# A change to a kernel

A Trainium2 kernel in raw Bass. Each change is traced through the code before it is run; then its result is given, and at the end why.

## The inputs

From the reference program:

~~~python
kernel_name = 'mk_xattn_ffn_d2_seqx_r8_35ece4'
~~~

The reference program's inputs, by name, type and shape:

~~~text
x: float32 [16, 128, 128]
ctx_1024: float32 [16, 120, 128]
L0_xattn_Wq: float32 [128, 128]
L0_xattn_bq: float32 [128]
L0_xattn_Wk: float32 [128, 128]
L0_xattn_bk: float32 [128]
L0_xattn_Wv: float32 [128, 128]
L0_xattn_bv: float32 [128]
L0_xattn_Wo: float32 [128, 128]
L0_xattn_bo: float32 [128]
L0_xattn_w1: float32 [64, 3]
L0_xattn_b1: float32 [64]
L0_xattn_w2: float32 [64, 64]
L0_xattn_b2: float32 [64]
L0_xattn_w3: float32 [1, 64]
L0_xattn_b3: float32 [1]
L0_ffn_norm_scale: float32 [128]
L0_ffn_w_router: float32 [8, 128]
L0_ffn_w_up: float32 [8, 512, 128]
L0_ffn_w_down: float32 [8, 128, 256]
L1_xattn_Wq: float32 [8, 128, 128]
L1_xattn_bq: float32 [8, 128]
L1_xattn_Wk: float32 [8, 128, 128]
L1_xattn_bk: float32 [8, 128]
L1_xattn_Wv: float32 [8, 128, 128]
L1_xattn_bv: float32 [8, 128]
L1_xattn_Wc: float32 [128, 1024]
L1_xattn_bc: float32 [128]
L1_ffn_router_w: float32 [128, 8]
L1_ffn_router_b: float32 [8]
L1_ffn_W1: float32 [8, 128, 64]
L1_ffn_b1: float32 [8, 64]
L1_ffn_W2: float32 [8, 64, 128]
L1_ffn_b2: float32 [8, 128]
~~~

## The kernel

This version passes the check below. Parts that the changes do not touch are left out, as marked.

~~~python
import math
from contextlib import ExitStack
import numpy as np
import concourse.bass as bass
from concourse import mybir
F32 = mybir.dt.float32
BF16 = mybir.dt.bfloat16
U32 = mybir.dt.uint32
ALU = mybir.AluOpType
ACT = mybir.ActivationFunctionType
AX_X = mybir.AxisListType.X
P = 128
NB, LQ, LK, D = 16, 128, 120, 128
H0, DK0 = 16, 8
DH0 = 64
NE = 8
HID0 = 256
H1, E1 = 8, 128
K1, DILATIONS = 64, (1, 2, 4, 8)
F1 = 64
LOG_T_MIN, LOG_T_MAX = math.log(0.1), math.log(10.0)
LN_EPS, RMS_EPS = 1e-5, 1e-6
NEG = -1.0e9
BH = NB * H0
X_GROUPS = 4
HALF0 = H0 // 2
UP_TILES = 2 * HID0 // P
DN_TILES = HID0 // P
H1_TILES = NE * F1 // P
def shape_constants():
    ident = np.eye(P, dtype=np.float32)
    part = np.arange(P)[:, None]
    headmask = (part // DK0 == np.arange(H0)[None, :]).astype(np.float32)
    mask = np.full((LQ, len(DILATIONS), LK), NEG, np.float64)
    for n, dil in enumerate(DILATIONS):
        count = np.zeros((LQ, LK))
# ... lines 37 to 42 left out
    iota = np.tile(np.arange(NE, dtype=np.float32), (P, 1))
# ... lines 44 to 46 left out
    expert_rows = ((part % NE)[:, :, None] == (2 * np.arange(H1_TILES)[:, None] + np.arange(P)[None, :] // F1)[None]
                   ).astype(np.float32)
    cols, at, parts = {}, 0, []
# ... lines 50 to 55 left out
    return cols, np.ascontiguousarray(np.concatenate(parts, axis=1))
def software_pipeline(eng, stages, n=NB, peel=4):
    assert all(lag <= peel - 2 for lag, _ in stages) and (n - peel) % 2 == 0
    def step(b, parity):
        for lag, stage in stages:
            if not isinstance(b, int) or 0 <= b - lag < n:
                stage(b - lag, (parity - lag) % 2)
    for b in range(peel):
        step(b, b % 2)
    with eng.Fori(0, (n - peel) // 2) as i:
        for parity in range(2):
            step(i * 2 + (peel + parity), parity)
    for b in range(n, n + peel):
        step(b, b % 2)
def reused(eng, sem, b, per=1):
    if not isinstance(b, int) or b >= 2:
        eng.wait_ge(sem, (b - 1) * per)
def build(nc, cols, t, out):
    with ExitStack() as ctx:
        def sb(name, shape, dt=F32):
            return ctx.enter_context(nc.sbuf_tensor(name, shape, dt))[:]
        def sem(name):
            return ctx.enter_context(nc.semaphore(name))
        psum = ctx.enter_context(nc.psum_tensor("psum", [P, 8, 512], F32))
        BANK_KEEP, BANK_TAIL = 7, 6
        cst = sb("cst", [P, cols["window"][1]])
        ident = cst[:, slice(*cols["ident"])]
        headmask = cst[:, slice(*cols["headmask"])]
# ... lines 84 to 86 left out
        sel = cst[:, slice(*cols["sel"])].rearrange("p (c q) -> p c q", c=3)
        x = sb("x", [P, NB, D])
        ctxT = sb("ctxT", [P, NB, LK])
        qT = sb("qT", [P, NB, LQ])
        kT = sb("kT", [P, NB, LK])
        v0 = sb("v0", [LK, NB, D])
        xT = sb("xT", [P, NB, LQ])
        gate = sb("gate", [P, NB, NE])
        bnout = sb("bnout", [P, BH, 6])
        rowneg = sb("rowneg", [P, BH])
        negmax = sb("negmax", [P, 2, H0])
        qsum = sb("qsum", [P, NB])
        ksum = sb("ksum", [P, NB])
        invt = sb("invt", [P, BH])
        invtT = sb("invtT", [P, NB])
        small = sb("small", [P, 8, BH])
        ones = sb("ones", [P, P])
        onesb = sb("onesb", [P, LK], BF16)
        w4T = sb("w4T", [P, 4, D])
        upT = sb("upT", [P, NE * UP_TILES, P])
        dnT = sb("dnT", [P, NE * DN_TILES, D])
# ... lines 108 to 115 left out
        uvec = sb("uvec", [P, H1])
# ... lines 117 to 137 left out
        mv = sb("mv", [P, 2, 2])
        rstd = sb("rstd", [P, 2, 4])
        mean0 = sb("mean0", [P, NB, 2])
        rstd0 = sb("rstd0", [P, NB])
        xn = sb("xn", [P, 2, D])
        xnT = sb("xnT", [P, 2, LQ])
        work = sb("work", [P, 13312])
        def area(at, n):
            return work[:, at:at + n]
        W_UP, W_DN, W_L1, W_C = 2048, 6144, 8192, 11264
        upN = area(W_UP, 4096).rearrange("p (t d) -> p t d", d=D)
        dnN = area(W_DN, 2048).rearrange("p (e h) -> p e h", e=NE)
        l1N = area(W_L1, 3072).rearrange("p (w h d) -> p w h d", w=3, h=H1)
        wcN = area(W_C, 1024).rearrange("p (h e) -> p h e", h=H1)
        wcT = area(W_C + 1024, 1024).rearrange("p (h o) -> p h o", h=H1)
        wa = sb("wa", [P, 8688])
        kexp = wa[:, 0:3840].rearrange("p (z h k) -> p z h k", z=2, h=H0)
        prob = wa[:, 3840:7680].rearrange("p (z h k) -> p z h k", z=2, h=H0)
        craw = wa[0:LK, 7680:7936].rearrange("p (z d) -> p z d", z=2)
        xc = wa[:, 7936:8432].rearrange("p (z c) -> p z c", z=2)
        qs = wa[:, 8432:8688].rearrange("p (z q) -> p z q", z=2)
        mrow = wa[:, 0:H0 * LQ].bitcast(BF16).rearrange("p (z c) -> p z c", z=2)
# ... lines 160 to 163 left out
        ktS = area(8192, 240).rearrange("p (z k) -> p z k", z=2)
        qsc = area(8432, 256).rearrange("p (z q) -> p z q", z=2)
        rden = area(8688, 256).rearrange("p (z q) -> p z q", z=2)
        oT = area(8944, 256).rearrange("p (z q) -> p z q", z=2)
        xr = area(9200, 256).rearrange("p (z d) -> p z d", z=2)
        mparts = sb("mparts", [P, 2, 2, LQ], BF16)
        silu = area(0, 512).rearrange("p (z c) -> p z c", z=2)
        hT = area(512, 512).rearrange("p (z c) -> p z c", z=2)
        q2 = area(1024, 2048).rearrange("p (z h q) -> p z h q", z=2, h=H1)
        s1 = area(3072, 1920).rearrange("p (z h k) -> p z h k", z=2, h=H1)
        e1 = area(4992, 1920).rearrange("p (z h k) -> p z h k", z=2, h=H1)
        a1 = area(6912, 1920).rearrange("p (z h k) -> p z h k", z=2, h=H1)
        a1T = area(8832, 2048)[0:LK].rearrange("p (z h q) -> p z h q", z=2, h=H1)
        vw = area(10880, 2048)[0:LK].rearrange("p (z h d) -> p z h d", z=2, h=H1)
        cS = area(12928, 240).rearrange("p (z k) -> p z k", z=2)
        d8 = sb("d8", [P, 2, 6, H1])
        h1 = wa[:, 0:1024].rearrange("p (z m q) -> p z m q", z=2, m=H1_TILES)
        gm = wa[:, 1024:1280].rearrange("p (z d) -> p z d", z=2)
        yacc = wa[:, 1280:1536].rearrange("p (z d) -> p z d", z=2)
        hg = wa[:, 1536:2560].rearrange("p (z m q) -> p z m q", z=2, m=H1_TILES)
        expert_rows = wa[:, 4096:4608].rearrange("p (m c) -> p m c", m=H1_TILES)
        lg = small[:, 1, 0:P].rearrange("p (b e) -> p b e", b=NB)
        mx8 = small[:, 1, P:2 * P].rearrange("p (b e) -> p b e", b=NB)
        ix8 = sb("ix8", [P, NB, 8], U32)
        rt = sb("rt", [P, 6, NB])
        u1s = small[:, 2, 0:P].rearrange("p (b h) -> p b h", b=NB)
        oh = small[:, 0, :].rearrange("p (j b e) -> p j b e", j=2, b=NB)
        mscratch = nc.dram_tensor("mscratch", (2, NB, H0, LQ), BF16, kind="Internal").ap()
        def banks(a, n, parts=P):
            return psum[0:parts, a:a + n, :]
        keep = psum[:, BANK_KEEP, :]
        logits0 = keep[:, 0:128].rearrange("p (b e) -> p b e", b=NB)
        u1 = keep[:, 128:256].rearrange("p (b e) -> p b e", b=NB)
# ... lines 197 to 203 left out
        wt_ps, wt_act, wt_dve = sem("wt_ps"), sem("wt_act"), sem("wt_dve")
        f_dve, f_pe, mlp_pe, mlp_act, temp_dve, l1_pe, l1_dve = (
            sem(n) for n in ("f_dve", "f_pe", "mlp_pe", "mlp_act", "temp_dve", "l1_pe", "l1_dve"))
# ... lines 207 to 212 left out
        b_kt, b_v, b_qsc, b_qexp, b_s, b_exp, b_od, b_rden, b_oT, b_y, b_x1, b_x = (
            sem("b_" + n) for n in ("kt", "v", "qsc", "qexp", "s", "exp", "od", "rden", "oT", "y", "x1", "x"))
        tails = {ph: {n: sem(f"{ph}t_{n}") for n in ("bn", "ag", "pool", "r", "xn", "xr", "tp", "ev", "lg", "keep")}
                 for ph in "bcd"}
        mrow_zero = sem("mrow_zero")
        r_dve, r_act, gates_set = sem("r_dve"), sem("r_act"), sem("gates_set")
        c_up, c_silu, c_h, c_dn, c_acc = (sem("c_" + n) for n in ("up", "silu", "h", "dn", "acc"))
        d_cs, d_q, d_q2, d_s, d_sm, d_max, d_mu, d_sh, d_exp, d_rs, d_a, d_tp, d_aT, d_vwp, d_vw, d_y, d_x = (
            sem("d_" + n) for n in ("cs", "q", "q2", "s", "sm", "max", "mu", "sh", "exp", "rs", "a", "tp",
                                    "aT", "vwp", "vw", "y", "x"))
        d_u = sem("d_u")
        e_gt, e_gts, e_h, e_g, e_gm, e_gps, e_hg, e_y, e_acc = (
            sem("e_" + n) for n in ("gt", "gts", "h", "g", "gm", "gps", "hg", "y", "acc"))
        e_out = [sem("e_out0"), sem("e_out1")]
        N_FIRST, N_W, N_LATE = 13, 15, 8 + NB
# ... lines 228 to 328 left out
        WC_GROUPS = range(12, 14)
        N_GROUPS = 18
        RING_W = 4
        ACT_GROUPS = 9
        def weight_copies(ns, eng, groups):
            for g in groups:
                eng.wait_ge(wt_ps, g + 1)
                src = psum[:, g % RING_W, :].rearrange("p (i d) -> p i d", d=D)
                if g < ACT_GROUPS:
                    ns.copy(weight_groups()[g][0], src).then_inc(wt_act, 1)
                else:
                    ns.tensor_copy(weight_groups()[g][0], src).then_inc(wt_dve, 1)
        def group_copied(eng, g):
            if g < ACT_GROUPS:
                eng.wait_ge(wt_act, g + 1)
            else:
                eng.wait_ge(wt_dve, g - ACT_GROUPS + 1)
        T_CLIPPED, T_SCALED, T_PARTS = 2, 3, 7
        R_DIFF, R_COUNT = 4, 13
        @block.scalar
        def _(act):
            for g in range(X_GROUPS):
                act.dma_start(x[:, 4 * g:4 * g + 4, :], t["x"][4 * g:4 * g + 4].rearrange("b t d -> t b d")
                              ).then_inc(ld_x[g], 16)
            act.wait_ge(ld_first, 16 * N_FIRST)
            def a_project(b, z):
# ... lines 355 to 357 left out
                nc.scalar.activation(qs[:, z, :], psum[:, 1, 0:LQ], ACT.Identity, bias=bq0,
                                     accum_out=qsum[:, bass.ds(b, 1)]).then_inc(a_q, 1)
                nc.scalar.activation(kT[:, b, :], psum[:, 1, LQ:LQ + LK], ACT.Identity, bias=bk0,
                                     accum_out=ksum[:, bass.ds(b, 1)]).then_inc(a_k, 1)
            def a_turned(b, z):
                act.wait_ge(a_tps, b + 1)
                reused(act, a_qkv, b)
                reused(act, a_ctx, b)
                nc.scalar.copy(xc[:, z, :], psum[:, 0, 0:LQ + LK]).then_inc(a_xc, 1)
            def a_values(b, z):
                act.wait_ge(a_qkv, b + 1)
                nc.scalar.copy(v0[:, b, :], psum[0:LK, 2, 0:D]).then_inc(a_v, 1)
            def a_softmax(half):
                def run(b, z):
                    act.wait_ge(a_neg, b * 2 + half + 1)
                    if half == 0:
                        reused(act, a_bn, b, 2)
                    for h in range(HALF0):
                        hh = half * HALF0 + h
                        e = nc.scalar.activation(
                            prob[:, z, hh, :], psum[:, 3 + 2 * half + h // 4, (h % 4) * LK:(h % 4 + 1) * LK],
                            ACT.Exp, bias=negmax[:, z, hh:hh + 1])
                    e.then_inc(a_exp, 1)
# ... lines 381 to 394 left out
            for half in range(2):
                act.dma_start(mscratch[:, 8 * half:8 * half + 8].rearrange("c b h q -> (b h) c q"),
                              mparts[:, half, :, :]).then_inc(m_store, 16)
            def b_softmax(half):
                def run(b, z):
                    act.wait_ge(b_s, b * 2 + half + 1)
                    if half == 0:
                        reused(act, b_od, b)
                    nc.scalar.activation(
                        probT[:, z, half * HALF0:(half + 1) * HALF0, :].rearrange("p h q -> p (h q)"),
                        psum[0:LK, 2 * half:2 * half + 2, :].rearrange("p a c -> p (a c)"), ACT.Exp
                    ).then_inc(b_exp, 1)
                return run
            def tail_evict(ph):
                s = tails[ph]
                def run(b, z):
                    act.wait_ge(s["tp"], b + 1)
                    reused(act, s["keep"], b)
                    reused(act, s["lg"], b)
                    if ph == "b":
                        nc.scalar.mul(xnT[:, z, :], tail_ps, nscale).then_inc(s["ev"], 1)
                    else:
                        nc.scalar.copy(xnT[:, z, :], tail_ps).then_inc(s["ev"], 1)
                return run
            software_pipeline(act, [(5, tail_evict("b")), (1, b_softmax(0)), (1, b_softmax(1))], peel=8)
            def route_exp(n):
                act.wait_ge(r_dve, R_DIFF + n * R_COUNT)
                nc.scalar.activation(rt[:, 1, :], rt[:, 0, :], ACT.Exp).then_inc(r_act, 1)
            route_exp(0)
            def c_gates(experts):
                def run(b, z):
                    for e in experts:
                        act.wait_ge(c_up, b * NE + e + 1)
                        nc.scalar.activation(silu[:, e % 2, :], psum[:, e % 2, HID0:2 * HID0], ACT.Silu
                                             ).then_inc(c_silu, 1)
                return run
            software_pipeline(act, [(0, c_gates([0])), (3, tail_evict("c")), (0, c_gates(range(1, NE)))], peel=6)
            def d_vw_copy(b, z):
                act.wait_ge(d_vwp, b + 1)
                reused(act, d_y, b)
                nc.scalar.copy(vw[:, z].rearrange("p h d -> p (h d)"),
                               psum[0:LK, 4:6, :].rearrange("p a c -> p (a c)")).then_inc(d_vw, 1)
            def d_softmax(b, z):
# ... lines 438 to 458 left out
        def _(pool):
# ... lines 460 to 492 left out
            def tail_rstd(ph):
                s, per = tails[ph], 6 if ph == "b" else 2
                def run(b, z):
                    pool.wait_ge(s["ag"], b + 1)
                    reused(pool, s["xr" if ph == "b" else "xn"], b)
                    r = [rstd[:, z, i:i + 1] for i in range(4)]
                    var = mv[:, z, 1:2]
                    nc.gpsimd.tensor_tensor(r[0], var, eps[:, 1:2], ALU.add).then_inc(s["pool"], 1)
                    pool.wait_ge(s["pool"], b * per + 1)
                    nc.gpsimd.tensor_tensor(r[1], r[0], half_power, ALU.pow).then_inc(s["pool"], 1)
                    if ph == "b":
                        pool.wait_ge(s["pool"], b * per + 2)
                        nc.gpsimd.tensor_tensor(r[2], r[1], r[1], ALU.mult).then_inc(s["pool"], 1)
                        pool.wait_ge(s["pool"], b * per + 3)
                        nc.gpsimd.tensor_tensor(r[0], r[2], var, ALU.mult).then_inc(s["pool"], 1)
                        pool.wait_ge(s["pool"], b * per + 4)
                        nc.gpsimd.tensor_tensor(r[2], r[0], eps[:, 2:3], ALU.add).then_inc(s["pool"], 1)
                        pool.wait_ge(s["pool"], b * per + 5)
                        nc.gpsimd.tensor_tensor(r[3], r[2], half_power, ALU.pow).then_inc(s["pool"], 1)
                return run
            def tail_keep(ph):
                s = tails[ph]
                def run(b, z):
                    pool.wait_ge(s["ev"], b + 1)
                    nc.gpsimd.tensor_copy(xT[:, b, :], xnT[:, z, :]).then_inc(s["keep"], 1)
                return run
            def b_stage(b, z):
                reused(pool, b_s, b, 2)
                nc.gpsimd.tensor_copy(ktS[:, z, :], kT[:, b, :]).then_inc(b_kt, 1)
                reused(pool, b_od, b)
                nc.gpsimd.tensor_copy(
                    vpad[:, z].rearrange("p g (i c) -> p g i c", c=40)[:, :, :, 0:DK0],
                    v0[:, b, :].rearrange("p (g i j) -> p g i j", g=4, j=DK0)).then_inc(b_v, 1)
            pool.wait_ge(a_s, 2 * NB)
            pool.wait_ge(a_bn, 2 * NB)
            pool.wait_ge(a_xc, NB)
            nc.gpsimd.memset(wa[:, 0:H0 * LQ], 0.0).then_inc(mrow_zero, 1)
            nc.gpsimd.memset(vpad[:, :, :, :], 0.0).then_inc(consts_set, 1)
            pool.wait_ge(consts_set, 6)
            pool.wait_ge(l1_pe, 2)
            software_pipeline(pool, [(0, b_stage), (3, tail_rstd("b")), (5, tail_keep("b"))], peel=8)
            software_pipeline(pool, [(2, tail_rstd("c")), (3, tail_keep("c"))], peel=6)
            def d_stage(b, z):
                reused(pool, d_vwp, b)
                nc.gpsimd.tensor_copy(cS[:, z, :], ctxT[:, b, :]).then_inc(d_cs, 1)
            software_pipeline(pool, [(2, d_stage), (4, tail_rstd("d")), (6, tail_keep("d"))], peel=8)
        @block.vector
        def _(dve):
# ... lines 541 to 564 left out
            def carrier():
                n = len(carriers)
                carriers.append(sem(f"carried{n}"))
                def stats_wait(b, *waits):
                    for s, v in waits + ((carriers[n], b),):
                        if not isinstance(v, int) or v > 0:
                            dve.wait_ge(s, v)
                    nc.vector.memset(carried[:, n:n + 1], 0.0).then_inc(carriers[n], 1)
                return stats_wait
# ... lines 574 to 580 left out
                def run(b, z):
                    dve.wait_ge(a_s, b * 2 + half + 1)
                    if half == 0:
                        reused(dve, a_exp, b, 2)
                        reused(dve, a_nkeep, b)
                    nc.vector.tensor_reduce(
                        negmax[:, z, half * HALF0:(half + 1) * HALF0].rearrange("p (a h) -> p a h", a=2),
                        psum[:, 3 + 2 * half:5 + 2 * half, 0:4 * LK].rearrange("p a (h k) -> p a h k", k=LK),
                        AX_X, ALU.max, negate=True).then_inc(a_neg, 1)
# ... lines 590 to 592 left out
                def run(b, z):
                    stats_wait(b, (a_exp, b * 2 + half + 1))
                    for h in range(half * HALF0, (half + 1) * HALF0):
                        s = nc.vector.bn_stats(bnout[:, bass.ds(b * H0 + h, 1), :].rearrange("p a s -> p (a s)"),
                                               prob[:, z, h, :])
                    s.then_inc(a_bn, 1)
# ... lines 599 to 604 left out
            HALF_KEYS = LK // 2
# ... lines 606 to 658 left out
            def b_expand(half):
                def run(b, z):
                    dve.wait_ge(b_qsc, b + 1)
                    reused(dve, b_s, b, 2)
                    heads = slice(half * HALF0, (half + 1) * HALF0)
                    nc.vector.tensor_tensor(qexp[:, z, heads, :],
                                            qsc[:, z, :].unsqueeze(1).to_broadcast([P, HALF0, LQ]),
                                            headmask[:, heads].unsqueeze(2).to_broadcast([P, HALF0, LQ]), ALU.mult
                                            ).then_inc(b_qexp, 1)
                return run
            def b_recip(b, z):
                dve.wait_ge(b_od, b + 1)
                reused(dve, b_oT, b)
                nc.vector.reciprocal(rden[:, z, :], psum[:, 4, LQ:2 * LQ]).then_inc(b_rden, 1)
            def b_norm(b, z):
                dve.wait_ge(b_rden, b + 1)
                reused(dve, b_y, b)
                nc.vector.tensor_tensor(oT[:, z, :], psum[:, 4, 0:LQ], rden[:, z, :], ALU.mult).then_inc(b_oT, 1)
            def b_residual(b, z):
                dve.wait_ge(b_y, b + 1)
                nc.vector.tensor_tensor(x[:, b, :], psum[:, 5, 0:D], x[:, b, :], ALU.add).then_inc(b_x1, 1)
            def tail_stats(ph, ready, per):
                s, stats_wait = tails[ph], carrier()
                def run(b, z):
                    stats_wait(b, (ready, (b + 1) * per), (s["ag"], b - 1))
                    nc.vector.bn_stats(bn6[:, z, :], x[:, b, :]).then_inc(s["bn"], 1)
                return run
            def tail_aggr(ph):
                s, stats_wait, pool_per = tails[ph], carrier(), 6 if ph == "b" else 2
                def run(b, z):
                    stats_wait(b, (s["bn"], b + 1), (s["pool"], (b - 1) * pool_per), (s["xn"], b - 1))
                    nc.vector.bn_aggr(mv[:, z, :], bn6[:, z, :]).then_inc(s["ag"], 1)
                return run
            def tail_norm(ph):
                s, pool_per = tails[ph], 6 if ph == "b" else 2
                def run(b, z):
                    dve.wait_ge(s["pool"], (b + 1) * pool_per)
                    reused(dve, s["tp"], b)
                    if ph == "b":
                        reused(dve, s["xr"], b)
                    i = nc.vector.tensor_scalar(xn[:, z, :], x[:, b, :], mv[:, z, 0:1], rstd[:, z, 1:2],
                                                ALU.subtract, ALU.mult)
                    i.then_inc(s["xn"], 1)
                return run
            def tail_rms(b, z):
                s = tails["b"]
                dve.wait_ge(s["xn"], b + 1)
                nc.vector.tensor_scalar(xr[:, z, :], xn[:, z, :], rstd[:, z, 3:4], None, ALU.mult).then_inc(s["xr"], 1)
                nc.vector.tensor_tensor(x[:, b, :], x[:, b, :], xn[:, z, :], ALU.add).then_inc(b_x, 1)
            software_pipeline(dve, [(0, b_scale), (4, tail_norm("b")), (0, b_expand(0)), (4, tail_rms),
                                    (3, b_residual), (0, b_expand(1)), (3, tail_stats("b", b_x1, 1)), (2, b_recip),
                                    (3, tail_aggr("b")), (2, b_norm)], peel=8)
            def route(n, logits, bias):
                at = n * R_COUNT
                count = [at]
                def done(ins):
                    count[0] += 1
                    ins.then_inc(r_dve, 1)
                def after_all():
                    dve.wait_ge(r_dve, count[0])
                if bias is None:
                    done(nc.vector.tensor_copy(lg[:, :, :], logits))
# ... lines 721 to 746 left out
                    done(nc.vector.tensor_tensor(oh[:, j], oh[:, j], rt[:, 3 - j, :].unsqueeze(2).to_broadcast([P, NB, NE]),
                                                 ALU.mult))
                after_all()
                done(nc.vector.tensor_tensor(gate[:, :, :], oh[:, 0], oh[:, 1], ALU.add))
                after_all()
                assert count[0] == at + R_COUNT
            dve.wait_ge(tails["b"]["lg"], NB)
            dve.wait_ge(b_x, NB)
            route(0, logits0, None)
            def c_hidden(b, e):
                u = b * NE + e
                dve.wait_ge(c_silu, u + 1)
                if not isinstance(u, int) or u >= 2:
                    dve.wait_ge(c_dn, u - 1)
                nc.vector.tensor_tensor(hT[:, e % 2, :], psum[:, e % 2, 0:HID0], silu[:, e % 2, :], ALU.mult
                                        ).then_inc(c_h, 1)
            def c_accumulate(b, e):
                u = b * NE + e
                dve.wait_ge(c_dn, u + 1)
                if e:
                    dve.wait_ge(c_acc, u)
                nc.vector.scalar_tensor_tensor(out=x[:, b, :], in0=psum[:, 2 + e % 2, 0:D],
                                               scalar=gate[:, b, e:e + 1], in1=x[:, b, :],
                                               op0=ALU.mult, op1=ALU.add).then_inc(c_acc, 1)
            def c_rest(b, z):
                for e in range(1, NE):
                    c_hidden(b, e)
                    c_accumulate(b, e - 1)
            software_pipeline(dve, [(0, lambda b, z: c_hidden(b, 0)), (1, lambda b, z: c_accumulate(b, NE - 1)),
                                    (2, tail_norm("c")), (1, tail_stats("c", c_acc, NE)), (0, c_rest),
                                    (1, tail_aggr("c"))], peel=6)
            def d_queries(b, z):
                dve.wait_ge(d_q, b + 1)
                reused(dve, d_s, b)
                nc.vector.tensor_tensor(q2[:, z].rearrange("p (a h) q -> p a h q", a=2),
                                        psum[:, 0:2, :].rearrange("p a (h q) -> p a h q", q=LQ),
                                        cvec.rearrange("p (a h) -> p a h", a=2).unsqueeze(3).to_broadcast([P, 2, 4, LQ]),
                                        ALU.add).then_inc(d_q2, 1)
            def d_scores(b, z):
                dve.wait_ge(d_s, b + 1)
# ... lines 787 to 797 left out
                reused(dve, d_sh, b)
                nc.vector.tensor_tensor(d8[:, z, 2, :], u1s[:, b, :], d8[:, z, 0, :], ALU.subtract).then_inc(d_mu, 1)
                dve.wait_ge(d_mu, b + 1)
                nc.vector.tensor_tensor(d8[:, z, 3, :], u1s[:, b, :], d8[:, z, 2, :], ALU.subtract).then_inc(d_sh, 1)
            def d_weights(b, z):
                dve.wait_ge(d_exp, b + 1)
# ... lines 804 to 807 left out
                nc.vector.tensor_tensor(a1[:, z], e1[:, z], d8[:, z, 1, :].unsqueeze(2).to_broadcast([P, H1, LK]),
                                        ALU.mult).then_inc(d_a, 1)
            def d_residual(b, z):
                dve.wait_ge(d_y, b + 1)
                nc.vector.tensor_tensor(x[:, b, :], psum[:, BANK_TAIL, 128:128 + D], x[:, b, :], ALU.add
                                        ).then_inc(d_x, 1)
            dve.wait_ge(tails["c"]["lg"], NB)
            nc.vector.tensor_tensor(u1s[:, :, :], u1, ubias.unsqueeze(1).to_broadcast([P, NB, H1]), ALU.add
                                    ).then_inc(d_u, 1)
            dve.wait_ge(d_u, 1)
            software_pipeline(dve, [(5, tail_norm("d")), (1, d_scores), (0, d_queries), (2, d_weights),
                                    (4, d_residual), (4, tail_stats("d", d_x, 1)), (4, tail_aggr("d"))], peel=8)
            dve.wait_ge(tails["d"]["lg"], NB)
            route(1, logits1, rb1)
            dve.wait_ge(e_gt, 1)
            nc.vector.tensor_copy(gateT[:, :], psum[:, BANK_TAIL, 0:P]).then_inc(e_gts, 1)
            dve.wait_ge(e_gts, 1)
            def e_mask(b, z):
# ... lines 826 to 828 left out
            def e_weigh(b, z):
# ... lines 830 to 832 left out
                nc.vector.tensor_tensor(hg[:, z].rearrange("p m q -> p (m q)"), psum[:, 2 + z, :],
                                        h1[:, z].rearrange("p m q -> p (m q)"), ALU.mult).then_inc(e_hg, 1)
            def e_residual(b, z):
                dve.wait_ge(e_y, b + 1)
                if not isinstance(b, int) or b >= 2:
                    dve.wait_ge(e_out[z], (b - z) * 8)
                nc.vector.tensor_tensor(yacc[:, z, :], psum[:, 4 + z, 0:D], x[:, b, :], ALU.add).then_inc(e_acc, 1)
            software_pipeline(dve, [(0, e_mask), (1, e_weigh), (2, e_residual)])
        @block.tensor
        def _(pe):
            def turn(dst, src, k):
                return nc.tensor.transpose(dst, src, ident[0:k, 0:k])
# ... lines 845 to 877 left out
                def run(b, z):
                    pe.wait_ge(a_q, b + 1)
                    pe.wait_ge(a_kexp, b + 1)
                    if not isinstance(b, int) or b >= 1:
                        pe.wait_ge(a_exp, b * 2 + half - 1)
                    for j in range(2):
                        h = half * HALF0 + 4 * j
                        m = nc.tensor.matmul(psum[:, 3 + 2 * half + j, 0:4 * LK], qs[:, z, :],
                                             kexp[:, z, h:h + 4, :].rearrange("p h k -> p (h k)"), start=True, stop=True)
                    m.then_inc(a_s, 1)
# ... lines 888 to 936 left out
            def tail_turn(ph):
                s = tails[ph]
                def run(b, z):
                    pe.wait_ge(s["xr" if ph == "b" else "xn"], b + 1)
                    if not isinstance(b, int) or b >= 1:
                        pe.wait_ge(s["ev"], b)
                    if ph == "d":
                        pe.wait_ge(d_x, min(b + 2, NB) if isinstance(b, int) else b + 2)
                    turn(tail_ps, (xr if ph == "b" else xn)[:, z, :], P).then_inc(s["tp"], 1)
                return run
            def tail_logits(ph, dst, weights):
                s = tails[ph]
                def run(b, z):
                    pe.wait_ge(s["ev"], b + 1)
                    nc.tensor.matmul(dst[:, b, :], xnT[:, z, :], weights, start=True, stop=True).then_inc(s["lg"], 1)
                return run
            def b_scores(half):
                def run(b, z):
                    pe.wait_ge(b_qexp, b * 2 + half + 1)
                    pe.wait_ge(b_kt, b + 1)
                    if not isinstance(b, int) or b >= 1:
                        pe.wait_ge(b_exp, b * 2 + half - 1)
                    for j in range(2):
                        h = half * HALF0 + 4 * j
                        nc.tensor.matmul(psum[0:LK, 2 * half + j, :], ktS[:, z, :],
                                         qexp[:, z, h:h + 4, :].rearrange("p h q -> p (h q)"), start=True, stop=False)
                    pe.wait_ge(ld_m[z], (b - z + 2) * 8)
                    for j in range(2):
                        h, dst = half * HALF0 + 4 * j, psum[0:LK, 2 * half + j, :]
                        m = nc.tensor.matmul(dst, onesb[:, :], mrow[:, z, h * LQ:(h + 4) * LQ], start=False, stop=True)
                    m.then_inc(b_s, 1)
                return run
# ... lines 969 to 980 left out
            def b_project(b, z):
                pe.wait_ge(b_oT, b + 1)
                if not isinstance(b, int) or b >= 1:
                    pe.wait_ge(b_x1, b)
                nc.tensor.matmul(psum[:, 5, 0:D], oT[:, z, :], w4T[:, 3, :], start=True, stop=False)
                nc.tensor.matmul(psum[:, 5, 0:D], ones[0:1, :], bout0[:, :], start=False, stop=True).then_inc(b_y, 1)
            pe.wait_ge(temp_dve, T_PARTS)
            software_pipeline(pe, [(5, tail_turn("b")), (1, b_scores(0)), (3, b_project), (2, b_output),
                                   (5, tail_logits("b", logits0, routerT)), (1, b_scores(1))], peel=8)
            def c_up_project(b, e):
                u = b * NE + e
                if not isinstance(u, int) or u >= 2:
                    pe.wait_ge(c_h, u - 1)
                for i in range(UP_TILES):
                    m = nc.tensor.matmul(psum[:, e % 2, i * LQ:(i + 1) * LQ], upT[:, e * UP_TILES + i, :], xT[:, b, :],
                                         start=True, stop=True)
                m.then_inc(c_up, 1)
            def c_down_project(b, e):
                u = b * NE + e
                pe.wait_ge(c_h, u + 1)
                if not isinstance(u, int) or u >= 2:
                    pe.wait_ge(c_acc, u - 1)
                for i in range(DN_TILES):
                    m = nc.tensor.matmul(psum[:, 2 + e % 2, 0:D], hT[:, e % 2, i * LQ:(i + 1) * LQ],
                                         dnT[:, e * DN_TILES + i, :], start=(i == 0), stop=(i == DN_TILES - 1))
                m.then_inc(c_dn, 1)
            def c_rest(b, z):
                for e in range(1, NE):
                    c_up_project(b, e)
                    c_down_project(b, e - 1)
            pe.wait_ge(tails["b"]["keep"], NB)
            software_pipeline(pe, [(0, lambda b, z: c_up_project(b, 0)), (1, lambda b, z: c_down_project(b, NE - 1)),
                                   (3, tail_turn("c")), (0, c_rest), (3, tail_logits("c", u1, uvec))], peel=6)
            def d_queries(b, z):
                if not isinstance(b, int) or b >= 1:
                    pe.wait_ge(d_q2, b)
                for h in range(H1):
                    m = nc.tensor.matmul(psum[:, h // 4, (h % 4) * LQ:(h % 4 + 1) * LQ], qk1[:, h, :], xT[:, b, :],
                                         start=True, stop=True)
                m.then_inc(d_q, 1)
# ... lines 1021 to 1084 left out
_INS = ['x', 'ctx_1024', 'L0_xattn_Wq', 'L0_xattn_bq', 'L0_xattn_Wk', 'L0_xattn_bk', 'L0_xattn_Wv', 'L0_xattn_bv',
# ... lines 1086 to 1089 left out
def kernel(**inputs):
# ... lines 1091 to 1097 left out
    for name, value in [(n, inputs[n]) for n in _INS] + [("consts", consts)]:
        a = _np.ascontiguousarray(value)
        arrays[f"in_{name}_dram"] = a
        t[name] = nc.dram_tensor(f"in_{name}_dram", a.shape, _mybir.dt.from_np(a.dtype), kind="ExternalInput").ap()
    out = nc.dram_tensor("out_0_dram", (NB, LQ, D), F32, kind="ExternalOutput").ap()
# ... lines 1103 to 1106 left out
~~~

## The check

Each version is built for the chip and then run in the instruction-level simulator with its race detector on. The run must end, and the outputs must be finite and agree with the reference within bounds. A version can fail by a data race, a semaphore race, a deadlock, NaN or inf, wrong values, a read of memory that it has not written, or a refusal by the build. The simulator fills memory that was never written with NaN and refuses most reads of bytes that still belong to an earlier tile.

## Change 1, to the kernel above

~~~diff
--- before.py
+++ after.py
@@ -4,6 +4,7 @@
 import concourse.bass as bass
 from concourse import mybir
 F32 = mybir.dt.float32
+F32R = mybir.dt.float32r
 BF16 = mybir.dt.bfloat16
 U32 = mybir.dt.uint32
 ALU = mybir.AluOpType
@@ -27,6 +28,8 @@
 UP_TILES = 2 * HID0 // P
 DN_TILES = HID0 // P
 H1_TILES = NE * F1 // P
+SEQS = 4
+GROUPS = NB // SEQS
 def shape_constants():
     ident = np.eye(P, dtype=np.float32)
     part = np.arange(P)[:, None]
@@ -67,6 +70,15 @@
             step(i * 2 + (peel + parity), parity)
     for b in range(n, n + peel):
         step(b, b % 2)
+def expert_slots(eng, first, slot, n=GROUPS):
+    for g in range(2):
+        for e in range(NE):
+            slot(g, e)
+            if g == 0 and e == 0:
+                first()
+    with eng.Fori(2, n) as g:
+        for e in range(NE):
+            slot(g, e)
 def reused(eng, sem, b, per=1):
     if not isinstance(b, int) or b >= 2:
         eng.wait_ge(sem, (b - 1) * per)
@@ -74,6 +86,10 @@
     with ExitStack() as ctx:
         def sb(name, shape, dt=F32):
             return ctx.enter_context(nc.sbuf_tensor(name, shape, dt))[:]
+        def shared(name, shape, parts):
+            with nc.sbuf_tensor(name, shape, F32) as a:
+                whole = a[:]
+            return whole, [sb(*part) for part in parts]
         def sem(name):
             return ctx.enter_context(nc.semaphore(name))
         psum = ctx.enter_context(nc.psum_tensor("psum", [P, 8, 512], F32))
@@ -90,14 +106,15 @@
         qT = sb("qT", [P, NB, LQ])
         kT = sb("kT", [P, NB, LK])
         v0 = sb("v0", [LK, NB, D])
-        xT = sb("xT", [P, NB, LQ])
+        xT, (x_hi,) = shared("xT", [P, NB, LQ], [("x_hi", [P, NB, LQ], F32R)])
+        scored, (x_lo,) = shared("scored", [P, 8 * BH], [("x_lo", [P, NB, LQ], F32R)])
         gate = sb("gate", [P, NB, NE])
-        bnout = sb("bnout", [P, BH, 6])
-        rowneg = sb("rowneg", [P, BH])
+        bnout = scored[:, 0:6 * BH].rearrange("p (r s) -> p r s", s=6)
+        rowneg = scored[:, 6 * BH:7 * BH]
         negmax = sb("negmax", [P, 2, H0])
         qsum = sb("qsum", [P, NB])
         ksum = sb("ksum", [P, NB])
-        invt = sb("invt", [P, BH])
+        invt = scored[:, 7 * BH:8 * BH]
         invtT = sb("invtT", [P, NB])
         small = sb("small", [P, 8, BH])
         ones = sb("ones", [P, P])
@@ -141,7 +158,8 @@
         rstd0 = sb("rstd0", [P, NB])
         xn = sb("xn", [P, 2, D])
         xnT = sb("xnT", [P, 2, LQ])
-        work = sb("work", [P, 13312])
+        work, (_, up_lo) = shared("work", [P, 13552], [("work_head", [P, 9456], F32),
+                                                       ("up_lo", [P, NE * UP_TILES, P], F32R)])
         def area(at, n):
             return work[:, at:at + n]
         W_UP, W_DN, W_L1, W_C = 2048, 6144, 8192, 11264
@@ -150,7 +168,9 @@
         l1N = area(W_L1, 3072).rearrange("p (w h d) -> p w h d", w=3, h=H1)
         wcN = area(W_C, 1024).rearrange("p (h e) -> p h e", h=H1)
         wcT = area(W_C + 1024, 1024).rearrange("p (h o) -> p h o", h=H1)
-        wa = sb("wa", [P, 8688])
+        wa, (_, up_hi) = shared("wa", [P, 8688], [("wa_head", [P, 3328], F32),
+                                                  ("up_hi", [P, NE * UP_TILES, P], F32R)])
+        sb("wa_rest", [P, 8688 - 3328 - 4096])
         kexp = wa[:, 0:3840].rearrange("p (z h k) -> p z h k", z=2, h=H0)
         prob = wa[:, 3840:7680].rearrange("p (z h k) -> p z h k", z=2, h=H0)
         craw = wa[0:LK, 7680:7936].rearrange("p (z d) -> p z d", z=2)
@@ -167,8 +187,8 @@
         oT = area(8944, 256).rearrange("p (z q) -> p z q", z=2)
         xr = area(9200, 256).rearrange("p (z d) -> p z d", z=2)
         mparts = sb("mparts", [P, 2, 2, LQ], BF16)
-        silu = area(0, 512).rearrange("p (z c) -> p z c", z=2)
-        hT = area(512, 512).rearrange("p (z c) -> p z c", z=2)
+        silu = area(0, 1024).rearrange("p (j c) -> p j c", j=DN_TILES)
+        hT = area(1024, 2048).rearrange("p (z j c) -> p z j c", z=2, j=DN_TILES)
         q2 = area(1024, 2048).rearrange("p (z h q) -> p z h q", z=2, h=H1)
         s1 = area(3072, 1920).rearrange("p (z h k) -> p z h k", z=2, h=H1)
         e1 = area(4992, 1920).rearrange("p (z h k) -> p z h k", z=2, h=H1)
@@ -181,7 +201,7 @@
         gm = wa[:, 1024:1280].rearrange("p (z d) -> p z d", z=2)
         yacc = wa[:, 1280:1536].rearrange("p (z d) -> p z d", z=2)
         hg = wa[:, 1536:2560].rearrange("p (z m q) -> p z m q", z=2, m=H1_TILES)
-        expert_rows = wa[:, 4096:4608].rearrange("p (m c) -> p m c", m=H1_TILES)
+        expert_rows = wa[:, 7424:7936].rearrange("p (m c) -> p m c", m=H1_TILES)
         lg = small[:, 1, 0:P].rearrange("p (b e) -> p b e", b=NB)
         mx8 = small[:, 1, P:2 * P].rearrange("p (b e) -> p b e", b=NB)
         ix8 = sb("ix8", [P, NB, 8], U32)
@@ -216,6 +236,7 @@
                  for ph in "bcd"}
         mrow_zero = sem("mrow_zero")
         r_dve, r_act, gates_set = sem("r_dve"), sem("r_act"), sem("gates_set")
+        b_hi, b_lo, b_xhi, c_gate = sem("b_hi"), sem("b_lo"), sem("b_xhi"), sem("c_gate")
         c_up, c_silu, c_h, c_dn, c_acc = (sem("c_" + n) for n in ("up", "silu", "h", "dn", "acc"))
         d_cs, d_q, d_q2, d_s, d_sm, d_max, d_mu, d_sh, d_exp, d_rs, d_a, d_tp, d_aT, d_vwp, d_vw, d_y, d_x = (
             sem("d_" + n) for n in ("cs", "q", "q2", "s", "sm", "max", "mu", "sh", "exp", "rs", "a", "tp",
@@ -344,6 +365,7 @@
             else:
                 eng.wait_ge(wt_dve, g - ACT_GROUPS + 1)
         T_CLIPPED, T_SCALED, T_PARTS = 2, 3, 7
+        STATS_SLOTS, NORM_SLOTS, TURN_SLOTS, LOGITS_SLOTS = (range(a, a + SEQS) for a in (1, 2, 3, 4))
         R_DIFF, R_COUNT = 4, 13
         @block.scalar
         def _(act):
@@ -416,19 +438,27 @@
                     else:
                         nc.scalar.copy(xnT[:, z, :], tail_ps).then_inc(s["ev"], 1)
                 return run
-            software_pipeline(act, [(5, tail_evict("b")), (1, b_softmax(0)), (1, b_softmax(1))], peel=8)
+            def b_split(b, z):
+                tiles = bass.ds(b * 2, 2)
+                nc.scalar.copy(up_hi[:, tiles, :], upT[:, tiles, :]).then_inc(b_hi, 1)
+            act.wait_ge(l1_pe, 2)
+            act.wait_ge(wt_dve, N_GROUPS - ACT_GROUPS)
+            software_pipeline(act, [(5, tail_evict("b")), (1, b_softmax(0)), (1, b_softmax(1)), (1, b_split)], peel=8)
             def route_exp(n):
                 act.wait_ge(r_dve, R_DIFF + n * R_COUNT)
                 nc.scalar.activation(rt[:, 1, :], rt[:, 0, :], ACT.Exp).then_inc(r_act, 1)
             route_exp(0)
-            def c_gates(experts):
-                def run(b, z):
-                    for e in experts:
-                        act.wait_ge(c_up, b * NE + e + 1)
-                        nc.scalar.activation(silu[:, e % 2, :], psum[:, e % 2, HID0:2 * HID0], ACT.Silu
-                                             ).then_inc(c_silu, 1)
-                return run
-            software_pipeline(act, [(0, c_gates([0])), (3, tail_evict("c")), (0, c_gates(range(1, NE)))], peel=6)
+            def c_slot(g, e):
+                if e in TURN_SLOTS and not (isinstance(g, int) and g == 0):
+                    sq = e - TURN_SLOTS[0]
+                    tail_evict("c")((g - 1) * SEQS + sq, sq % 2)
+                for j in range(DN_TILES):
+                    v = (g * NE + e) * DN_TILES + j
+                    act.wait_ge(c_gate, v + 1)
+                    nc.scalar.activation(silu[:, j, :], psum[:, 2 * j + 1, :], ACT.Silu).then_inc(c_silu, 1)
+            expert_slots(act, lambda: None, c_slot)
+            for sq in range(SEQS):
+                tail_evict("c")((GROUPS - 1) * SEQS + sq, sq % 2)
             def d_vw_copy(b, z):
                 act.wait_ge(d_vwp, b + 1)
                 reused(act, d_y, b)
@@ -514,7 +544,13 @@
                 s = tails[ph]
                 def run(b, z):
                     pool.wait_ge(s["ev"], b + 1)
-                    nc.gpsimd.tensor_copy(xT[:, b, :], xnT[:, z, :]).then_inc(s["keep"], 1)
+                    if ph == "b":
+                        nc.gpsimd.tensor_copy(x_hi[:, b, :], xnT[:, z, :]).then_inc(b_xhi, 1)
+                        pool.wait_ge(b_xhi, b + 1)
+                        nc.gpsimd.tensor_tensor(x_lo[:, b, :], xnT[:, z, :], x_hi[:, b, :].bitcast(F32), ALU.subtract
+                                                ).then_inc(s["keep"], 1)
+                    else:
+                        nc.gpsimd.tensor_copy(xT[:, b, :], xnT[:, z, :]).then_inc(s["keep"], 1)
                 return run
             def b_stage(b, z):
                 reused(pool, b_s, b, 2)
@@ -530,8 +566,19 @@
             nc.gpsimd.memset(vpad[:, :, :, :], 0.0).then_inc(consts_set, 1)
             pool.wait_ge(consts_set, 6)
             pool.wait_ge(l1_pe, 2)
-            software_pipeline(pool, [(0, b_stage), (3, tail_rstd("b")), (5, tail_keep("b"))], peel=8)
-            software_pipeline(pool, [(2, tail_rstd("c")), (3, tail_keep("c"))], peel=6)
+            def b_split(b, z):
+                tiles = bass.ds(b * 2, 2)
+                pool.wait_ge(b_hi, b + 1)
+                nc.gpsimd.tensor_tensor(up_lo[:, tiles, :], upT[:, tiles, :], up_hi[:, tiles, :].bitcast(F32), ALU.subtract
+                                        ).then_inc(b_lo, 1)
+            software_pipeline(pool, [(0, b_stage), (3, tail_rstd("b")), (2, b_split), (5, tail_keep("b"))], peel=8)
+            def c_tails(g):
+                for stage, sq in ((tail_rstd, 0), (tail_rstd, 1), (tail_rstd, 2), (tail_keep, 0), (tail_rstd, 3),
+                                  (tail_keep, 1), (tail_keep, 2), (tail_keep, 3)):
+                    stage("c")(g * SEQS + sq, sq % 2)
+            c_tails(0)
+            with pool.Fori(1, GROUPS) as g:
+                c_tails(g)
             def d_stage(b, z):
                 reused(pool, d_vwp, b)
                 nc.gpsimd.tensor_copy(cS[:, z, :], ctxT[:, b, :]).then_inc(d_cs, 1)
@@ -677,10 +724,10 @@
             def b_residual(b, z):
                 dve.wait_ge(b_y, b + 1)
                 nc.vector.tensor_tensor(x[:, b, :], psum[:, 5, 0:D], x[:, b, :], ALU.add).then_inc(b_x1, 1)
-            def tail_stats(ph, ready, per):
+            def tail_stats(ph, ready):
                 s, stats_wait = tails[ph], carrier()
-                def run(b, z):
-                    stats_wait(b, (ready, (b + 1) * per), (s["ag"], b - 1))
+                def run(b, z, count=None):
+                    stats_wait(b, (ready, b + 1 if count is None else count), (s["ag"], b - 1))
                     nc.vector.bn_stats(bn6[:, z, :], x[:, b, :]).then_inc(s["bn"], 1)
                 return run
             def tail_aggr(ph):
@@ -706,7 +753,7 @@
                 nc.vector.tensor_scalar(xr[:, z, :], xn[:, z, :], rstd[:, z, 3:4], None, ALU.mult).then_inc(s["xr"], 1)
                 nc.vector.tensor_tensor(x[:, b, :], x[:, b, :], xn[:, z, :], ALU.add).then_inc(b_x, 1)
             software_pipeline(dve, [(0, b_scale), (4, tail_norm("b")), (0, b_expand(0)), (4, tail_rms),
-                                    (3, b_residual), (0, b_expand(1)), (3, tail_stats("b", b_x1, 1)), (2, b_recip),
+                                    (3, b_residual), (0, b_expand(1)), (3, tail_stats("b", b_x1)), (2, b_recip),
                                     (3, tail_aggr("b")), (2, b_norm)], peel=8)
             def route(n, logits, bias):
                 at = n * R_COUNT
@@ -750,31 +797,55 @@
                 done(nc.vector.tensor_tensor(gate[:, :, :], oh[:, 0], oh[:, 1], ALU.add))
                 after_all()
                 assert count[0] == at + R_COUNT
-            dve.wait_ge(tails["b"]["lg"], NB)
-            dve.wait_ge(b_x, NB)
-            route(0, logits0, None)
-            def c_hidden(b, e):
-                u = b * NE + e
-                dve.wait_ge(c_silu, u + 1)
-                if not isinstance(u, int) or u >= 2:
-                    dve.wait_ge(c_dn, u - 1)
-                nc.vector.tensor_tensor(hT[:, e % 2, :], psum[:, e % 2, 0:HID0], silu[:, e % 2, :], ALU.mult
-                                        ).then_inc(c_h, 1)
-            def c_accumulate(b, e):
-                u = b * NE + e
+            def route_experts():
+                dve.wait_ge(tails["b"]["lg"], NB)
+                dve.wait_ge(b_x, NB)
+                route(0, logits0, None)
+            def c_hidden(g, e):
+                u = g * NE + e
+                for j in range(DN_TILES):
+                    v = u * DN_TILES + j
+                    dve.wait_ge(c_silu, v + 1)
+                    dve.wait_ge(c_up, v + 1)
+                    if not isinstance(u, int) or u >= 2:
+                        dve.wait_ge(c_dn, u - 1)
+                    nc.vector.tensor_tensor(hT[:, e % 2, j, :], psum[:, 2 * j, :], silu[:, j, :], ALU.mult
+                                            ).then_inc(c_h, 1)
+            def c_accumulate(g, e):
+                u = g * NE + e
                 dve.wait_ge(c_dn, u + 1)
                 if e:
                     dve.wait_ge(c_acc, u)
-                nc.vector.scalar_tensor_tensor(out=x[:, b, :], in0=psum[:, 2 + e % 2, 0:D],
-                                               scalar=gate[:, b, e:e + 1], in1=x[:, b, :],
-                                               op0=ALU.mult, op1=ALU.add).then_inc(c_acc, 1)
-            def c_rest(b, z):
-                for e in range(1, NE):
-                    c_hidden(b, e)
-                    c_accumulate(b, e - 1)
-            software_pipeline(dve, [(0, lambda b, z: c_hidden(b, 0)), (1, lambda b, z: c_accumulate(b, NE - 1)),
-                                    (2, tail_norm("c")), (1, tail_stats("c", c_acc, NE)), (0, c_rest),
-                                    (1, tail_aggr("c"))], peel=6)
+                for sq in range(SEQS):
+                    b = g * SEQS + sq
+                    i = nc.vector.scalar_tensor_tensor(out=x[:, b, :], in0=psum[:, 4 + e % 2, sq * D:(sq + 1) * D],
+                                                       scalar=gate[:, b, e:e + 1], in1=x[:, b, :],
+                                                       op0=ALU.mult, op1=ALU.add)
+                i.then_inc(c_acc, 1)
+            c_stats, c_aggr, c_norm = tail_stats("c", c_acc), tail_aggr("c"), tail_norm("c")
+            def c_tail(g, stage, sq):
+                b, z = g * SEQS + sq, sq % 2
+                if stage is c_stats:
+                    stage(b, z, (g + 1) * NE)
+                    c_aggr(b, z)
+                else:
+                    stage(b, z)
+            def c_slot(g, e):
+                c_hidden(g, e)
+                if e:
+                    c_accumulate(g, e - 1)
+                elif not isinstance(g, int) or g:
+                    c_accumulate(g - 1, NE - 1)
+                if not isinstance(g, int) or g:
+                    if e in NORM_SLOTS:
+                        c_tail(g - 1, c_norm, e - NORM_SLOTS[0])
+                    if e in STATS_SLOTS:
+                        c_tail(g - 1, c_stats, e - STATS_SLOTS[0])
+            expert_slots(dve, route_experts, c_slot)
+            c_accumulate(GROUPS - 1, NE - 1)
+            for stage, sq in ((c_stats, 0), (c_stats, 1), (c_norm, 0), (c_stats, 2), (c_norm, 1), (c_stats, 3),
+                              (c_norm, 2), (c_norm, 3)):
+                c_tail(GROUPS - 1, stage, sq)
             def d_queries(b, z):
                 dve.wait_ge(d_q, b + 1)
                 reused(dve, d_s, b)
@@ -816,7 +887,7 @@
                                     ).then_inc(d_u, 1)
             dve.wait_ge(d_u, 1)
             software_pipeline(dve, [(5, tail_norm("d")), (1, d_scores), (0, d_queries), (2, d_weights),
-                                    (4, d_residual), (4, tail_stats("d", d_x, 1)), (4, tail_aggr("d"))], peel=8)
+                                    (4, d_residual), (4, tail_stats("d", d_x)), (4, tail_aggr("d"))], peel=8)
             dve.wait_ge(tails["d"]["lg"], NB)
             route(1, logits1, rb1)
             dve.wait_ge(e_gt, 1)
@@ -987,30 +1058,48 @@
             pe.wait_ge(temp_dve, T_PARTS)
             software_pipeline(pe, [(5, tail_turn("b")), (1, b_scores(0)), (3, b_project), (2, b_output),
                                    (5, tail_logits("b", logits0, routerT)), (1, b_scores(1))], peel=8)
-            def c_up_project(b, e):
-                u = b * NE + e
-                if not isinstance(u, int) or u >= 2:
-                    pe.wait_ge(c_h, u - 1)
-                for i in range(UP_TILES):
-                    m = nc.tensor.matmul(psum[:, e % 2, i * LQ:(i + 1) * LQ], upT[:, e * UP_TILES + i, :], xT[:, b, :],
-                                         start=True, stop=True)
-                m.then_inc(c_up, 1)
-            def c_down_project(b, e):
-                u = b * NE + e
-                pe.wait_ge(c_h, u + 1)
+            def c_up_project(g, e):
+                columns = lambda a: a[:, bass.ds(g * SEQS, SEQS), :].rearrange("p b q -> p (b q)")
+                for j in range(DN_TILES):
+                    v = (g * NE + e) * DN_TILES + j
+                    if not isinstance(v, int) or v >= DN_TILES:
+                        pe.wait_ge(c_h, v - 1)
+                    for bank, tile, done in ((2 * j + 1, DN_TILES + j, c_gate), (2 * j, j, c_up)):
+                        w = e * UP_TILES + tile
+                        nc.tensor.matmul(psum[:, bank, :], up_hi[:, w, :], columns(x_hi), start=True, stop=False)
+                        nc.tensor.matmul(psum[:, bank, :], up_hi[:, w, :], columns(x_lo), start=False, stop=False)
+                        nc.tensor.matmul(psum[:, bank, :], up_lo[:, w, :], columns(x_hi), start=False, stop=True
+                                         ).then_inc(done, 1)
+            def c_down_project(g, e):
+                u = g * NE + e
+                pe.wait_ge(c_h, (u + 1) * DN_TILES)
                 if not isinstance(u, int) or u >= 2:
                     pe.wait_ge(c_acc, u - 1)
-                for i in range(DN_TILES):
-                    m = nc.tensor.matmul(psum[:, 2 + e % 2, 0:D], hT[:, e % 2, i * LQ:(i + 1) * LQ],
-                                         dnT[:, e * DN_TILES + i, :], start=(i == 0), stop=(i == DN_TILES - 1))
+                for sq in range(SEQS):
+                    for j in range(DN_TILES):
+                        m = nc.tensor.matmul(psum[:, 4 + e % 2, sq * D:(sq + 1) * D],
+                                             hT[:, e % 2, j, sq * LQ:(sq + 1) * LQ], dnT[:, e * DN_TILES + j, :],
+                                             start=(j == 0), stop=(j == DN_TILES - 1))
                 m.then_inc(c_dn, 1)
-            def c_rest(b, z):
-                for e in range(1, NE):
-                    c_up_project(b, e)
-                    c_down_project(b, e - 1)
+            c_turn, c_logits = tail_turn("c"), tail_logits("c", u1, uvec)
+            def c_slot(g, e):
+                tails_too = not isinstance(g, int) or g > 0
+                if tails_too and e in TURN_SLOTS:
+                    c_turn((g - 1) * SEQS + e - TURN_SLOTS[0], (e - TURN_SLOTS[0]) % 2)
+                c_up_project(g, e)
+                if e:
+                    c_down_project(g, e - 1)
+                elif tails_too:
+                    c_down_project(g - 1, NE - 1)
+                if tails_too and e in LOGITS_SLOTS:
+                    c_logits((g - 1) * SEQS + e - LOGITS_SLOTS[0], (e - LOGITS_SLOTS[0]) % 2)
             pe.wait_ge(tails["b"]["keep"], NB)
-            software_pipeline(pe, [(0, lambda b, z: c_up_project(b, 0)), (1, lambda b, z: c_down_project(b, NE - 1)),
-                                   (3, tail_turn("c")), (0, c_rest), (3, tail_logits("c", u1, uvec))], peel=6)
+            pe.wait_ge(b_lo, NB)
+            expert_slots(pe, lambda: None, c_slot)
+            c_down_project(GROUPS - 1, NE - 1)
+            for stage, sq in ((c_turn, 0), (c_turn, 1), (c_logits, 0), (c_turn, 2), (c_logits, 1), (c_turn, 3),
+                              (c_logits, 2), (c_logits, 3)):
+                stage((GROUPS - 1) * SEQS + sq, sq % 2)
             def d_queries(b, z):
                 if not isinstance(b, int) or b >= 1:
                     pe.wait_ge(d_q2, b)
~~~

### Trace

**Step 1. The diff in order.**
- Header: `F32R`, `SEQS = 4`, `GROUPS = 4`.
- `expert_slots` runs g = 0 and 1 unrolled, calling `first()` after slot (0,0), then a `Fori` over g = 2, 3.
- `shared` allocates a whole tensor, leaves its context, and allocates parts over the same bytes.
- `xT` is shared with `x_hi`; `scored` (`bnout`, `rowneg`, `invt`) with `x_lo`; `work` tail with `up_lo`; `wa` middle with `up_hi`.
- `silu` is 0:1024 and `hT` 1024:3072 of `work`; `expert_rows` moves to `wa` 7424:7936.
- New semaphores `b_hi`, `b_lo`, `b_xhi`, `c_gate`; slot ranges 1..4, 2..5, 3..6, 4..7.
- ACT: `b_split`, two waits, `c_slot`. Pool: `x_hi`/`x_lo` split, `b_split`, `c_tails`.
- DVE: `tail_stats` signature, `route_experts`, grouped `c_hidden` and `c_accumulate`, `c_slot`.
- PE: three float32r products per up tile into banks 0..3, down products into banks 4 and 5, `c_slot`.

**Step 2. Overlaid memory.** `wa_head` 3328 + `up_hi` 4096 + `wa_rest` 1264 = 8688, the size of `wa`. `work_head` 9456 + `up_lo` 4096 = 13552, the new `work`. `xr` ends at 9200 + 256 = 9456, so `up_lo` starts after it. `scored` is 8 × 256 = 2048 words, equal to 16 × 128 for `x_lo`. Net growth is 240 words, 960 bytes per partition, which is small.

**Step 3. Does `up_hi` (wa 3328:7424) overwrite live `kexp` or `prob`?** ACT runs `b_split(0)` after `b_softmax(0)` for item 0, which waits `b_s >= 1`. PE raises `b_s` only after `pe.wait_ge(b_kt, b + 1)`. Pool raises `b_kt` after `pool.wait_ge(a_s, 2 * NB)` and `pool.wait_ge(a_bn, 2 * NB)`. Both readers are finished by then. `mrow` covers 0:2048 only. The placement of `vpad`, `qexp` and `probT` is in lines left out.

**Step 4. `up_lo` and the x split.** Pool waits `l1_pe >= 2` before its b pipeline, and `b_hi >= b + 1` before reading `up_hi`. `x_lo` waits `b_xhi >= b + 1` after the `x_hi` write. PE waits `keep >= 16` and `b_lo >= 16` before its first up product, so all four float32r operands have been written under these names. All Pool operands are in SBUF.

**Step 5. Is the b pipeline still live?** Pool at step b runs `b_split(b-2)`, needing ACT step b-1. That ACT step needs `tp` for item b-6 and `b_s` for item b-2, whose `b_kt` Pool raised at step b-2. No cycle is visible there.

**Step 6. Up banks.** Take v = 2 (u = 1, j = 0): PE waits `c_h >= 1`, so hidden 0 has read banks 0 and `silu[:, 0]`; its `c_silu` wait covers the ACT read of bank 1. For v = 3 the wait is 2. For the middle v = 32 it is 31, and for the last v = 63 it is 62, each giving item v-2. The output is 4 × 128 = 512 words, one bank. Each bank's three products run start True, False, False in sequence.

**Step 7. Down banks.** u = 2 waits `c_acc >= 1`, so bank 4 was drained by u = 0; u = 31 waits 30. `hT[:, e % 2]` is rewritten at u = 2 after `c_dn >= 1`. Within a bank each sq pair is complete before the next `start`; the Trainium skill's "PSUM — Partial Sum Buffer" says that flag clears bits, not data, so finished columns survive.

**Step 8. Tails.** Stats for group g-1 ask `c_acc >= g * 8`. In slot (g, 1), `c_accumulate(g, 0)` comes after `c_accumulate(g-1, 7)`, issued in slot (g, 0), so the count of 8g is reachable. Turn of sq = 0 is in slot 3 and norm in slot 2, which agrees.

**Step 9. Where does routing sit on each engine?** The old DVE order was `route(0, logits0, None)` and then the first `c_hidden`. The new call is `expert_slots(dve, route_experts, c_slot)`, which runs `slot(g, e)` and then `if g == 0 and e == 0: first()`. DVE therefore executes `c_hidden(0, 0)` before any instruction of route 0. Its first wait, with v = 0, is `dve.wait_ge(c_silu, 1)`.

**Step 10. Who raises `c_silu` to 1?** Only the ACT `c_slot` does: `nc.scalar.activation(silu[:, j, :], ...).then_inc(c_silu, 1)`. On ACT the unchanged line `route_exp(0)` stands ahead of `expert_slots(act, lambda: None, c_slot)`. It executes `act.wait_ge(r_dve, R_DIFF + n * R_COUNT)`, that is `r_dve >= 4`.

**Step 11. Can `r_dve` reach 4 beforehand?** The printed increments are `ins.then_inc(r_dve, 1)` inside `done` of `route`. Route 0 starts with `at = 0`, `after_all` waits on counts from that base, and the closing assertion fixes 13 increments per route. Part of `route` is left out, but all of it lies behind the call in `route_experts`. With `first()` on DVE behind `c_hidden(0, 0)`, `r_dve` stays 0.

**Step 12. The state that results.** ACT holds at `r_dve >= 4`. DVE holds at `c_silu >= 1`. PE completes the up products for v = 0 and v = 1, then in slot (0,1) needs `c_h >= 1`, which DVE never gives. Pool holds in `tail_rstd("c")` on `ag`. ACT's empty callback does not move `route_exp(0)` behind slot (0,0). The cycle has two edges, both in program order on one queue, so no timing escapes it.

**Step 13. Weighing.** The riskiest overlay, `up_hi` over `prob`, is closed by Pool's `a_bn` wait carried through `b_kt` and `b_s`. No earlier race or illegal operand was found in the printed b phase. The group counts close too. The certain fault on every schedule is the ACT/DVE wait cycle at the start of phase c, so the forecast is a deadlock.

Verdict before the run: it deadlocks (chance of passing: 3 in 100).

### Result

The version deadlocked.

~~~text
DeadlockException: Deadlock detected!
simulate(): machine quiescent with 56 timeline(s) still parked — deadlock:
  core 0 I-1701: parked on SemWait { wait: SyncWait { sync_type: semaphore, id: 168, ant_name: Some("ct_ag"), wait_mode: sem_ge_imm, wait_value: Some(1), wait_reg: None }, receive_overhead_ns: 35 }
  core 0 I-176: parked on SemWait { wait: SyncWait { sync_type: semaphore, id: 226, ant_name: Some("e_acc"), wait_mode: sem_ge_imm, wait_value: Some(1), wait_reg: None }, receive_overhead_ns: 0 }
  core 0 I-3014: parked on SemWait { wait: SyncWait { sync_type: semaphore, id: 196, ant_name: Some("c_silu"), wait_mode: sem_ge_imm, wait_value: Some(1), wait_reg: None }, receive_overhead_ns: 11 }
  core 0 I-5500: parked on SemWait { wait: SyncWait { sync_type: semaphore, id: 197, ant_name: Some("c_h"), wait_mode: sem_ge_imm, wait_value: Some(1), wait_reg: None }, receive_overhead_ns: 29 }
[cut]
~~~

## Trying a fix

Steps 9 to 12 found this fault. `c_silu` at 1 is DVE's first wait in `c_hidden(0, 0)`, `c_h` at 1 is PE's for v = 2, and `ct_ag` at 1 is Pool's. ACT must run `route_exp(0)` after slot (0, 0), matching DVE's `route_experts` callback.

~~~diff
--- before.py
+++ after.py
@@ -448,5 +448,4 @@
                 act.wait_ge(r_dve, R_DIFF + n * R_COUNT)
                 nc.scalar.activation(rt[:, 1, :], rt[:, 0, :], ACT.Exp).then_inc(r_act, 1)
-            route_exp(0)
             def c_slot(g, e):
                 if e in TURN_SLOTS and not (isinstance(g, int) and g == 0):
@@ -457,5 +456,5 @@
                     act.wait_ge(c_gate, v + 1)
                     nc.scalar.activation(silu[:, j, :], psum[:, 2 * j + 1, :], ACT.Silu).then_inc(c_silu, 1)
-            expert_slots(act, lambda: None, c_slot)
+            expert_slots(act, lambda: route_exp(0), c_slot)
             for sq in range(SEQS):
                 tail_evict("c")((GROUPS - 1) * SEQS + sq, sq % 2)
~~~

ACT's slot (0, 0) needs only `c_gate` at 1 and 2, which PE supplies; DVE then finishes both hidden halves, enters route 0 and raises `r_dve` to 4 while ACT waits for exactly that. `silu` is now written before routing, but PE's `keep` wait orders it after phase b. The later tail waits close when counted. What remains is a hidden race in phase c or in the left-out loads, such as that of `expert_rows`. Chance of passing: 87 in 100.

The patched version passed the check.

The run confirms that phase c gets past its start and that the outputs agree with the reference; the patched version was not run on a chip. The patch cures the fault and adds no order beyond what DVE's own order already asks. It gives up no part of the change. DVE could instead call `route_experts` before its slots, as before the change, at the price of the first slot's place ahead of routing.

## Why change 1 failed

The deciding rule comes from the code: each engine executes its waits in program order, and no other increment can meet these two. The printed part of the message shows DVE's wait on `c_silu` but not ACT's on `r_dve`; the latter follows from the code, and the patch that passed bears it out. In the kernel before the change both engines routed before any expert work, so their orders agreed. A chip would hang too; the Trainium skill's page "Debugging Trainium Hangs" lists unsatisfiable semaphore waits as a cause of hangs (not run).

The trace in hindsight. Steps 9 to 11 decided it, by comparing where routing stands on DVE and on ACT. One step is false in its wording. Step 12 says "The cycle has two edges, both in program order on one queue". The cycle has two semaphore edges, `c_silu` and `r_dve`, and two program-order edges, one on the ACT queue and one on the DVE queue.

Step 11 rested partly on left-out lines of `route`, but all of them lie behind the moved call. The fix also rested on them, since they must raise `r_dve` to 4 before any wait for `r_act`; the passing run bears that out. Step 3 left the placement of `vpad`, `qexp` and `probT` open. The patched version keeps the overlays, the split and the group counts of steps 2 to 8 and passes the simulator check, which settles those doubts for the check but not for a chip.

To carry over. When a change moves a block that exchanges semaphores with another engine past work that also waits for that engine, check that the partner's half moved past the matching work too, by following each engine's first wait there to its only producer.
